# A change to a kernel

A Trainium2 kernel in Tile. Each change is traced through the code before it is run; then its result is given, and at the end why.

## The inputs

The reference program's inputs, by name, type and shape:

~~~text
x: float32 [16, 192, 64, 64]
L0_conv_m0: float32 [192, 3, 1]
L0_conv_m1: float32 [192, 3, 3]
L0_conv_m2: float32 [192, 3, 3]
L0_conv_m3: float32 [192, 1, 3]
L0_conv_b0: float32 [192, 3, 1]
L0_conv_b1: float32 [192, 3, 1]
L0_conv_b2: float32 [192, 3, 1]
L0_conv_b3: float32 [192, 1, 1]
L0_conv_f0: float32 [192, 3, 1]
L0_conv_f1: float32 [192, 3, 1]
L0_conv_f2: float32 [192, 3, 1]
L1_conv_W: float32 [192, 960]
L1_conv_b: float32 [192]
L2_conv_x_proj_weight: float32 [4, 38, 192]
L2_conv_dt_projs_weight: float32 [4, 192, 6]
L2_conv_dt_projs_bias: float32 [4, 192]
L2_conv_A_logs: float32 [768, 16]
L2_conv_Ds: float32 [768]
L3_conv_w3: float32 [192, 1, 3, 3]
L3_conv_w5: float32 [192, 1, 5, 5]
L3_conv_wh: float32 [192, 1, 1, 7]
L3_conv_wv: float32 [192, 1, 7, 1]
L3_conv_pw: float32 [192, 192]
L3_conv_gamma: float32 [192]
L3_conv_beta: float32 [192]
~~~

## The kernel

This version passes the check below. Parts that the changes do not touch are left out, as marked.

~~~python
from contextlib import ExitStack
import numpy as np
import concourse.bass as bass
import concourse.tile as tile
from concourse import mybir
from concourse.bass import ds
from concourse.masks import make_identity
from concourse._compat import with_exitstack
F32 = mybir.dt.float32
BF16 = mybir.dt.bfloat16
AF = mybir.ActivationFunctionType
ALU = mybir.AluOpType
AX = mybir.AxisListType
PSUM = bass.MemoryType.PSUM
DRAM = bass.MemoryType.DRAM
P = 128
C = 192
NT = 3
HW = 64
L = HW * HW
BLOCKS = [(0, 0), (1, 0), (0, 1), (1, 1), (2, 1), (1, 2), (2, 2)]
INTO = [[(n, ji) for n, (ji, jo) in enumerate(BLOCKS) if jo == j] for j in range(NT)]
NG = 6
GR = 96
K, N, R = 4, 16, 6
LC = 1024
NC_ = L // LC
ORDER = (1, 3, 0, 2)
RD = 2 * R
LATE = 4
TAPS = [(3, 0), (3, 6), (0, 3), (6, 3)] + [(y, x) for y in range(1, 6) for x in range(1, 6)]
PE_TAPS = 7
GP_TAPS = 8
class _InOrder:
    def __init__(self, tc, engine):
        self._tc, self._engine = tc, engine
    def __getattr__(self, name):
        call = getattr(self._engine, name)
        def run(*args, **kw):
            return self._tc.keep_in_program_order(call(*args, **kw))
        return run
class _Engines:
    def __init__(self, tc, in_order):
        nc = tc.nc
        of = (lambda e: _InOrder(tc, e)) if in_order else (lambda e: e)
        self.pe, self.act, self.dve = of(nc.tensor), of(nc.scalar), of(nc.vector)
        self.gps, self.sp = of(nc.gpsimd), of(nc.sync)
        self._in_order, self._table = in_order, None
    def table(self, *names):
        if self._in_order and self._table not in names:
            self._table = names[0]
            self.act.preload_act_table_set(names[0])
TANH = "exp_and_others"
SOFTPLUS = "softplus"
SIGMOID = "sigmoid_and_others"
@with_exitstack
def conv_preact_kernel(ctx: ExitStack, tc: tile.TileContext, a: dict):
# ... lines 58 to 60 left out
    npair = x_in.shape[0]
    def row_tiles(ap):
        return ap.rearrange("(j p) l -> p j l", p=P)
    dram = ctx.enter_context(tc.tile_pool(name="dram", bufs=1, space=DRAM))
    x1_d = dram.tile([NT * P, L], F32, name="x1_d")
    x3_d = dram.tile([npair, NT * P, L], F32, name="x3_d")
    z_d = dram.tile([npair, NT * P, L], F32, name="z_d")
    zstat_d = dram.tile([npair, P, NT * 2], F32, name="zstat_d")
    wm_d = dram.tile([P, NG, P + GR], F32, name="wm_d")
    wt_d = dram.tile([GR, NG, 2 * P], F32, name="wt_d")
    const = ctx.enter_context(tc.tile_pool(name="const", bufs=1))
    ident = const.tile([P, P], F32, name="ident")
    make_identity(nc, ident)
    BP = 96
    pick = const.tile([BP, 2 * N], BF16, name="pick")
    pick_mix = const.tile([BP, N, 2, 64], BF16, name="pick_mix")
# ... lines 77 to 84 left out
    def load(name, shape, pool=const):
        t = pool.tile(shape, F32, name="t_" + name, tag="t_" + name)
        nc.sync.dma_start(out=t, in_=a[name])
        return t
    grp = load("grp", [P, len(BLOCKS), P])
    dtw = const.tile([32 + RD, K, NT, P], F32, name="t_dtw")
    for r in (0, 32):
        nc.sync.dma_start(out=dtw[r : r + RD], in_=a["dtw"])
    dtb = load("dtb", [P, K, NT])
    a_neg = load("alog", [P, K, NT, N])
    dsk = load("dsk", [P, K, NT])
    b1c = load("b1c", [P, NT])
    wc = const.tile([P, NT, 7, 7], F32, name="wc")
    one_c = const.tile([P, 1], F32, name="one_c")
    minus_c = const.tile([P, 1], F32, name="minus_c")
    nc.vector.memset(one_c, 1.0)
    nc.vector.memset(minus_c, -1.0)
    skip = const.tile([P, NT, P], F32, name="skip")
    tf = const.tile([GR, 3, NG], F32, name="tf")
    sp0 = const.tile([GR, NG], F32, name="sp0")
    bias0 = const.tile([GR, NG, 2], F32, name="bias0")
    bias1 = const.tile([GR, NG, 2], F32, name="bias1")
    bias2 = const.tile([GR, NG, 2], F32, name="bias2")
    bias3 = const.tile([P, NT, 2], F32, name="bias3")
# ... lines 109 to 113 left out
    def exp_and_ln():
        tc.keep_in_program_order(nc.scalar.preload_act_table_set("natural_log_exp_and_others"))
    def softplus(o, v, pool, shape, bias=0.0):
        rows = shape[0]
        e = pool.tile([P] + shape[1:], F32, name="sp_e", tag="sp_e")[:rows]
        w1 = pool.tile([P] + shape[1:], F32, name="sp_w", tag="sp_w")[:rows]
        ln = pool.tile([P] + shape[1:], F32, name="sp_l", tag="sp_l")[:rows]
        nc.scalar.activation(e, v, AF.Abs, bias=bias)
        nc.scalar.activation(o, v, AF.Relu, bias=bias)
        nc.scalar.activation(e, e, AF.Exp, scale=-1.0)
        nc.scalar.activation(ln, e, AF.Ln, bias=1.0)
# ... lines 125 to 131 left out
    with tc.tile_pool(name="prep", bufs=1) as prep, tc.tile_pool(
        name="prep_ps", bufs=2, space=PSUM
    ) as pps:
# ... lines 135 to 141 left out
        w12 = prep.tile([GR, 2, NG, GR], F32, name="w12")
        w3 = prep.tile([GR, NG, 32], F32, name="w3")
# ... lines 144 to 160 left out
        for i, (src, dst) in enumerate(((bias0, bias1), (bias1, bias2))):
            for g in range(NG):
                pb = pps.tile([GR, 2], F32, name="pb", tag="pb")
# ... lines 164 to 167 left out
        for j in range(NT):
            pb3 = pps.tile([P, 2], F32, name="pb3", tag="pb3")
# ... lines 170 to 175 left out
        wm = prep.tile([P, NG, P + GR], F32, name="wm")
        wt = prep.tile([GR, NG, 2 * P], F32, name="wt")
        nc.vector.memset(wt[:, :, P : P + GR], 0.0)
        def product(name, m, n, left_t, right):
            o = prep.tile([P, P], F32, name=name, tag=name, bufs=2)[:m, :n]
            p = pps.tile([P, P], F32, name="prod", tag="prod")[:m, :n]
            nc.tensor.matmul(p, left_t, right, start=True, stop=True)
            nc.vector.tensor_copy(o, p)
            return o
        for g in range(NG):
# ... lines 186 to 188 left out
            into = prep.tile([GR, P], F32, name="into", tag="into", bufs=2)
# ... lines 190 to 214 left out
    class Made:
        def __init__(self, n):
            def d(name, shape, dtype=F32):
                return dram.tile(shape, dtype, name=f"{name}{n}")
            self.x2 = d("x2_d", [NT * P, L])
            self.b = d("b_d", [P, L])
            self.c = d("c_d", [P, L])
            self.dt = d("dt_d", [K * RD, L])
            self.bp = d("bp_d", [K, BP, L], BF16)
            self.cp = d("cp_d", [2 * 2 * N, L])
            self.dtp = d("dtp_d", [2 * RD, L])
            self.gm = const.tile([P, NT], F32, name=f"gm{n}")
            self.rstd = const.tile([P, NT], F32, name=f"rstd{n}")
    sets = [Made(n) for n in range(2)]
    def image(ap):
        return ap.rearrange("p (h w) -> p h w", w=HW)
    def columns(ap):
        return ap.rearrange("p (h w) -> p w h", w=HW)
    def normalise(eng, o, v, gm, rstd, j):
        eng.tensor_scalar(o, v, gm[:, j : j + 1], rstd[:, j : j + 1], ALU.subtract, ALU.mult)
    def on_scalar(E, o, v, less, rstd, j):
        E.act.activation(o, v, AF.Identity, bias=less[:, j : j + 1])
        E.act.activation(o, o, AF.Copy, scale=rstd[:, j : j + 1])
    class Banks:
        def __init__(self, pool, many):
            self._pool, self._turn, self._many = pool, 0, many
        def __call__(self, name, which=None):
            if which is None:
                which = self._turn = (self._turn + 1) % self._many
            return self._pool.tile([P, 512], F32, name=name, tag=f"ps{which}")
    def group_norm(E, st, stat, ps, gm, rstd):
        mv = stat.tile([P, NT, 2], F32, name="mv", tag="mv")
        mean = stat.tile([P, NT], F32, name="mean", tag="mean")
        d2 = stat.tile([P, NT], F32, name="d2", tag="d2")
        half = stat.tile([P, NT], F32, name="half", tag="half")
        E.dve.memset(half, -0.5)
        for j in range(NT):
            E.dve.bn_aggr(mv[:, j, :], st[:, j, :, :].rearrange("p c s -> p (c s)"))
        E.dve.tensor_copy(mean, mv[:, :, 0])
        def mean_of(src):
            s = ps("gn_sum")
            for jo in range(NT):
                for n, (b, ji) in enumerate(INTO[jo]):
                    E.pe.matmul(
                        s[:, jo : jo + 1],
                        grp[:, b, :],
                        src[:, ji : ji + 1],
                        start=(n == 0),
                        stop=(n == len(INTO[jo]) - 1),
                    )
                yield
            return s[:, :NT]
        s = yield from mean_of(mean)
        E.dve.tensor_scalar(gm, s, 1.0 / 6.0, None, ALU.mult)
        E.dve.tensor_tensor(d2, mean, gm, ALU.subtract)
        E.dve.tensor_tensor(d2, d2, d2, ALU.mult)
        E.dve.tensor_tensor(d2, d2, mv[:, :, 1], ALU.add)
        s = yield from mean_of(d2)
        E.dve.tensor_scalar(d2, s, 1.0 / 6.0, 1e-5, ALU.mult, ALU.add)
        E.gps.tensor_tensor(rstd, d2, half, ALU.pow)
    def front(i, o, E, ps, deep):
        with tc.tile_pool(name="f_st", bufs=1) as stat:
            sts = [stat.tile([P, NT, 8, 6], F32, name=f"fst{n}") for n in range(3)]
            gms = [stat.tile([P, NT], F32, name=f"fgm{n}") for n in range(2)]
            rstds = [stat.tile([P, NT], F32, name=f"frstd{n}") for n in range(2)]
            with tc.tile_pool(name="f0", bufs=3) as pool:
                got = {}
                def load(u):
                    if u < 4 * NT:
                        j, c = divmod(u, 4)
                        got[u] = pool.tile([P, 1024], F32, name="f0x")
                        E.sp.dma_start(
                            out=got[u], in_=row_tiles(x_in[i])[:, j, 1024 * c : 1024 * c + 1024]
                        )
                load(0)
                load(1)
                for u in range(4 * NT):
                    yield
                    load(u + 2)
                    j, c = divmod(u, 4)
                    x = got.pop(u)
                    for h in range(2):
                        E.dve.bn_stats(sts[0][:, j, 2 * c + h, :], x[:, 512 * h : 512 * h + 512])
            yield
            yield from group_norm(E, sts[0], stat, ps, gms[0], rstds[0])
            yield
            yield from layer0(i, E, ps, deep, sts[1], gms[0], rstds[0])
            yield from group_norm(E, sts[1], stat, ps, gms[1], rstds[1])
            yield
            yield from layer1(o, E, ps, deep, sts[2], gms[1], rstds[1])
            yield from group_norm(E, sts[2], stat, ps, o.gm, o.rstd)
            yield
            yield from project(o, E, ps)
            yield from split(o, E)
    def layer0(i, E, ps, deep, st, gm, rstd):
        with tc.tile_pool(name="l0w", bufs=1) as w_, tc.tile_pool(name="l0x", bufs=3) as xk, tc.tile_pool(
            name="l0", bufs=2
        ) as wk, tc.tile_pool(name="l0t", bufs=1) as tk:
            less = w_.tile([P, NT], F32, name="less")
            E.dve.tensor_scalar(less, gm, -1.0, None, ALU.mult)
            wm = w_.tile([P, NG, P + GR], F32, name="wms")
            wt = w_.tile([GR, NG, 2 * P], F32, name="wts")
            E.sp.dma_start(out=wm, in_=wm_d)
            E.sp.dma_start(out=wt, in_=wt_d)
            biases = (bias0, bias1, bias2)
            last = slice(GR, P)
            def stream(chunks, no):
                xs, xns, m0s, lus, tails = {}, {}, {}, {}, []
                def load(at):
                    if at < len(chunks):
                        ci = chunks[at]
                        j, c = divmod(ci, 8)
                        xs[ci] = xk.tile([P, 512], F32, name="l0_x", tag=f"l0_x{no}")
                        E.sp.dma_start(
                            out=xs[ci], in_=row_tiles(x_in[i])[:, j, 512 * c : 512 * c + 512]
                        )
                def norm(at):
                    if at < len(chunks):
                        ci = chunks[at]
                        xns[ci] = wk.tile([P, 512], F32, name="l0_xn", tag=f"l0_xn{no}")
                        on_scalar(E, xns[ci], xs[ci], less, rstd, ci // 8)
                units = [(ci, q) for ci in chunks for q in range(4)]
                def x_rows(u):
                    if u < len(units):
                        ci, q = units[u]
                        m0s[u] = wk.tile([P, 2, 512], F32, name="m0", tag=f"m0{no}")
                        for r in range(0, P, 32):
                            E.sp.dma_start(
                                out=m0s[u][r : r + 32, :, :],
                                in_=xns[ci][32 * q : 32 * q + 32, :]
                                .unsqueeze(1)
                                .to_broadcast([32, 2, 512]),
                            )
                def tanh(t, p, b, g, s, **kw):
                    E.table(TANH, SIGMOID)
                    E.act.activation(t, p, AF.Tanh, bias=biases[b][:, g, s : s + 1], **kw)
                def add(o, w, v):
                    E.pe.matmul(o, w, v, start=False, stop=True, skip_group_check=True)
                def out(ci, q, p, s):
                    rows = slice(32 * q, 32 * q + 32)
                    E.act.activation(
                        lus[ci][rows, s, :],
                        p[last, :],
                        AF.Identity,
                        bias=bias3[rows, ci // 8, s : s + 1],
                    )
                def tail(ci):
                    j, c = divmod(ci, 8)
                    lu, x = lus.pop(ci), xs.pop(ci)
                    sg = tk.tile([P, 512], F32, name="sg", tag=f"sg{no}")
                    E.gps.tensor_tensor(sg, lu[:, 0, :], lu[:, 1, :], ALU.add)
                    yield
                    yield
                    E.act.activation(sg, sg, AF.Sign)
                    yield
                    E.gps.tensor_tensor(lu, lu, sg.unsqueeze(1).to_broadcast([P, 2, 512]), ALU.mult)
                    yield
                    yield
                    E.table(SIGMOID)
                    E.act.activation(lu, lu, AF.Sigmoid, scale=-1.0)
                    yield
                    E.gps.tensor_tensor(sg, lu[:, 1, :], lu[:, 0, :], ALU.subtract)
                    yield
                    yield
                    E.act.activation(sg, sg, AF.Abs)
                    yield
                    yield
                    E.gps.tensor_scalar(sg, sg, 1e-6, None, ALU.max)
                    E.gps.tensor_tensor(x, x, sg, ALU.add)
                    yield
                    yield
                    E.dve.bn_stats(st[:, j, c, :], x)
                    E.sp.dma_start(out=row_tiles(x1_d)[:, j, 512 * c : 512 * c + 512], in_=x)
                def advance():
                    for g in list(tails):
                        if next(g, tails) is tails:
                            tails.remove(g)
                def first(u, s):
                    if u < len(units):
                        ci, q = units[u]
                        g = (4 * (ci // 8) + q) % NG
                        v = m0s[u][:GR, s, :]
                        tanh(v, v, 0, g, s, scale=sp0[:, g : g + 1])
                def close(before):
                    if before is not None:
                        ci, q, g, ba, t2 = before
                        for s in (1, 0):
                            add(ba[s], wt[:, g, P:], t2[:, s, :])
                            out(ci, q, ba[s], s)
                        if q == 3:
                            tails.append(tail(ci))
                load(0)
                load(1)
                yield "l0"
                norm(0)
                yield "l0"
                x_rows(0)
                yield "l0"
                for s in range(2):
                    first(0, s)
                yield "l0"
                before = None
                for u, (ci, q) in enumerate(units):
                    j, at = ci // 8, u // 4
                    g = (4 * j + q) % NG
                    advance()
                    m0 = m0s.pop(u)
                    if q == 0:
                        lus[ci] = wk.tile([P, 2, 512], F32, name="lu", tag=f"lu{no}")
                    close(before)
                    x_rows(u + 1)
                    yield "l0"
                    advance()
                    ba = [ps(f"p{s}", 2 * no + s) for s in range(2)]
                    t1 = tk.tile([GR, 2, 512], F32, name="t1", tag=f"t1{no}")
                    t2 = tk.tile([GR, 2, 512], F32, name="t2", tag=f"t2{no}")
                    for s in (1, 0):
                        E.pe.matmul(ba[s][:GR], wm[:, g, :GR], m0[:, s, :], start=True, stop=True)
                        tanh(t1[:, s, :], ba[s][:GR], 1, g, s)
                    if q == 1:
                        norm(at + 1)
                    if q == 3:
                        load(at + 2)
                        xns.pop(ci)
                    yield "l0"
                    for s in (1, 0):
                        advance()
                        E.pe.matmul(ba[s], wm[:, g, GR:], m0[:, s, :], start=True, stop=True)
                        add(ba[s], wt[:, g, :P], t1[:, s, :])
                        first(u + 1, s)
                        tanh(t2[:, s, :], ba[s][:GR], 2, g, s)
                        yield "l0"
                    before = ci, q, g, ba, t2
                close(before)
                while tails:
                    yield "l0"
                    advance()
                yield
            streams = [stream(list(range(n, 8 * NT, 3)), n) for n in range(3)] if deep else [
                stream(list(range(8 * NT)), 0)
            ]
            while streams:
                kind = None
                for g in list(streams):
                    kind = next(g, streams)
                    if kind is streams:
                        streams.remove(g)
                if streams:
                    yield kind
            yield
    def layer1(o, E, ps, deep, st, gm, rstd):
        with tc.tile_pool(name="l1w", bufs=1) as w_, tc.tile_pool(name="l1x", bufs=2) as xk, tc.tile_pool(
            name="l1r", bufs=6
        ) as rk:
            w1 = w_.tile([P, len(BLOCKS), 5, P], F32, name="w1s")
            E.sp.dma_start(out=w1, in_=a["w1"])
            xps, xrs, after = {}, {}, []
            def rows(c):
                return max(8 * c - 1, 0), min(8 * c + 9, HW)
            def load(c):
                if c < 8:
                    r0, r1 = rows(c)
                    xp = xps[c] = xk.tile([P, NT, 10, 66], F32, name="l1_xp")
                    E.gps.memset(xp[:, :, :, 0:1], 0.0)
                    E.gps.memset(xp[:, :, :, 65:66], 0.0)
                    if c == 0:
                        E.gps.memset(xp[:, :, 0, 1:65], 0.0)
                    if c == 7:
                        E.gps.memset(xp[:, :, 9, 1:65], 0.0)
                    for j in range(NT):
                        E.sp.dma_start(
                            out=xp[:, j, r0 - 8 * c + 1 : r1 - 8 * c + 1, 1:65],
                            in_=image(row_tiles(x1_d)[:, j, HW * r0 : HW * r1]),
                        )
            def load_r(c):
                if c < 8:
                    for j in range(NT):
                        xrs[c, j] = rk.tile([P, 512], F32, name="l1_xr")
                        E.sp.dma_start(
                            out=xrs[c, j], in_=row_tiles(x1_d)[:, j, 512 * c : 512 * c + 512]
                        )
            def norm(c, j):
                if c < 8:
                    r0, r1 = rows(c)
                    v = xps[c][:, j, r0 - 8 * c + 1 : r1 - 8 * c + 1, 1:65]
                    normalise(E.gps, v, v, gm, rstd, j)
            def done(c, jo, p):
                x = xrs.pop((c, jo))
                yield
                yield
                E.dve.scalar_tensor_tensor(x, p, b1c[:, jo : jo + 1], x, ALU.add, ALU.add)
                yield
                E.dve.bn_stats(st[:, jo, c, :], x)
                E.sp.dma_start(out=row_tiles(o.x2)[:, jo, 512 * c : 512 * c + 512], in_=x)
            def advance():
                for g in list(after):
                    if next(g, after) is after:
                        after.remove(g)
# ... lines 513 to 518 left out
            for c in range(8):
                at = 0
                for jo in range(NT):
                    p = ps("l1_p")
                    n, last = 0, 5 * len(INTO[jo]) - 1
                    for b, ji in INTO[jo]:
                        for s, (dy, dx) in enumerate(((0, 0), (0, 1), (0, -1), (1, 0), (-1, 0))):
                            E.pe.matmul(
# ... lines 527 to 541 left out
                            advance()
                    after.append(done(c, jo, p))
            while after:
                yield
                advance()
            yield
    def project(o, E, ps):
        with tc.tile_pool(name="pjw", bufs=1) as w_, tc.tile_pool(name="pjx", bufs=2) as xk:
            less = w_.tile([P, NT], F32, name="less")
            E.dve.tensor_scalar(less, o.gm, -1.0, None, ALU.mult)
            proj = w_.tile([P, NT, 2 * P + K * RD], F32, name="projs")
            E.sp.dma_start(out=proj, in_=a["proj"])
            xns = {}
            def load(c):
                if c < 8:
                    xns[c] = xk.tile([P, NT, 512], F32, name="pj_x")
                    for j in range(NT):
                        E.sp.dma_start(
                            out=xns[c][:, j, :],
                            in_=row_tiles(o.x2)[:, j, 512 * c : 512 * c + 512],
                        )
            load(0)
            yield
            for c in range(8):
# ... lines 566 to 570 left out
                for to, d0, m in ((o.b, 0, P), (o.c, P, P), (o.dt, 2 * P, K * RD)):
# ... lines 572 to 577 left out
                    r = xk.tile([P, 512], F32, name="pj_r", tag="pj_r")[:m]
# ... lines 579 to 581 left out
    def split(o, E):
        with tc.tile_pool(name="sp1", bufs=1) as one, tc.tile_pool(name="sp2", bufs=2) as two:
            nat = one.tile([P, L], F32, name="nat")
# ... lines 585 to 587 left out
            def load(m):
                if m < NC_:
                    bts[m] = two.tile([P, LC], F32, name="bt")
                    E.sp.dma_start(out=bts[m][64:128, :], in_=o.b[64:128, LC * m : LC * m + LC])
            def load_dt(m):
                if m < NC_:
                    dts[m] = one.tile([2 * RD, LC], F32, name="dtn")
                    E.sp.dma_start(
                        out=dts[m].rearrange("p (h w) -> p h w", w=LC // HW),
                        in_=image(o.dt[: 2 * RD, :])[:, :, 16 * m : 16 * m + 16],
                    )
# ... lines 599 to 602 left out
            for m in range(NC_):
                load(m + 1)
                cs = slice(LC * m, LC * m + LC)
                bt = bts.pop(m)
                ct = two.tile([P, LC], F32, name="ct")
                for rows, to in ((slice(0, 64), bt), (slice(64, 128), ct)):
                    E.act.copy(image(to[rows, :]), columns(nat[rows, :])[:, 16 * m : 16 * m + 16, :])
                    yield
                E.sp.dma_start(out=o.cp[:, cs], in_=ct[64:128, :])
                dt = one.tile([2 * RD, LC], F32, name="dtt")
                E.act.copy(image(dt), dts.pop(m).rearrange("p (h w) -> p w h", w=LC // HW))
                yield
                E.sp.dma_start(out=o.dtp[:, cs], in_=dt)
                load_dt(m + 1)
                for part in range(3):
                    h = one.tile([P, LC], BF16, name="part", tag=f"part{part}")
                    E.act.copy(h, bt)
                    if part < 2:
                        E.gps.tensor_tensor(bt, bt, h, ALU.subtract)
                    yield
                    for at, k in enumerate(ORDER):
                        E.sp.dma_start(
                            out=o.bp[k, 32 * part : 32 * part + 32, cs],
                            in_=h[32 * at : 32 * at + 32, :],
                        )
                yield
    def scans(i, o, st3, nxt):
        E = _Engines(tc, True)
        with ExitStack() as es:
            def pool(name, bufs, **kw):
                return es.enter_context(tc.tile_pool(name=name, bufs=bufs, **kw))
            one = pool("l2one", 1)
            two = pool("l2two", 2)
            hp = pool("l2h", 8)
            cp = pool("l2c", 4)
            sp_ = pool("l2s", 3)
            pb = pool("l2_pb", 2, space=PSUM)
            py = pool("l2_py", 1, space=PSUM)
            ps = Banks(pool("l2_ps", 1, space=PSUM), 2)
            X = one.tile([P, L], F32, name="X")
            Xt = one.tile([P, L], F32, name="Xt")
            todo = []
            for j in range(NT):
                for k in ORDER:
                    for m in range(NC_):
                        todo.append((j, k, (m if k < 2 else NC_ - 1 - m) * LC, m == 0))
            T = len(todo)
            total = T * N
            xns, xcs, state, bps, dts, made, ysum = {}, {}, {}, {}, {}, {}, {}
            cbs, dAs, pbs, hs = {}, {}, {}, {}
            def seq(t, k, at, n):
                v = image(t) if k % 2 == 0 else columns(t)
                return v[:, at // HW : (at + n) // HW, :]
            def load_bp(t):
                if t < T:
                    j, k, at, first = todo[t]
                    bps[t] = two.tile([BP, LC], BF16, name="bp")
                    E.sp.dma_start(out=bps[t], in_=o.bp[k, :, at : at + LC])
            def load_dt(t):
                if t < T:
                    j, k, at, first = todo[t]
                    dts[t] = one.tile([32 + RD, 512], F32, name="dt")
                    src, r = (o.dtp, RD * (k // 2)) if k % 2 else (o.dt, RD * (2 + k // 2))
                    for h in range(2):
                        E.sp.dma_start(
                            out=dts[t][32 * h : 32 * h + RD, :],
                            in_=src[r : r + RD, at + 512 * h : at + 512 * h + 512],
                        )
            def load_xn(j):
                if j < NT:
                    xns[j] = one.tile([P, L], F32, name="xn")
                    E.sp.dma_start(out=xns[j], in_=row_tiles(o.x2)[:, j, :])
            def norm_xn(j):
                if j < NT:
                    normalise(E.dve, xns[j], xns[j], o.gm, o.rstd, j)
            def load_xc(t):
                if t < T and todo[t][1] == 0:
                    j, k, at, first = todo[t]
                    xcs[t] = one.tile([P, LC], F32, name="xc")
                    E.sp.dma_start(out=xcs[t], in_=row_tiles(o.x2)[:, j, at : at + LC])
            def load_c(s):
                t, n = divmod(s, N)
                j, k, at, first = todo[t]
                cb = cbs[s] = cp.tile([P, LC], F32, name="cb")
                src, row = (o.c, 64 + 16 * k) if k % 2 == 0 else (o.cp, 16 * (k - 1))
                for b, rows in {
                    0: ((0, slice(0, P)),),
                    1: ((0, slice(0, 64)), (1, slice(64, P))),
                    2: ((1, slice(0, P)),),
                }[j]:
                    r = row + N * b + n
                    E.sp.dma_start(
                        out=cb[rows, :],
                        in_=src[r : r + 1, at : at + LC].to_broadcast([rows.stop - rows.start, LC]),
                    )
            def step_rest(t):
                j, k, at, first = todo[t]
                dt = dts.pop(t)
                v = py.tile([P, LC], F32, name="v", tag="ysum")
                for h in range(2):
                    rows = slice(32 * h, 32 * h + RD)
                    E.pe.matmul(
                        v[:, 512 * h : 512 * h + 512],
                        dtw[rows, k, j, :],
                        dt[rows, :],
                        start=True,
                        stop=True,
                    )
                delta = two.tile([P, LC], F32, name="delta")
                E.table(SOFTPLUS)
                E.act.activation(delta, v, AF.Softplus, bias=dtb[:, k, j : j + 1])
                yield
                du = two.tile([P, LC], F32, name="du")
                E.gps.tensor_tensor(image(du), image(delta), seq(xns[j], k, at, LC), ALU.mult)
                made[t] = delta, du
            def decay(s):
                t, n = divmod(s, N)
                j, k, at, first = todo[t]
                dA = dAs[s] = two.tile([P, LC], F32, name="dA")
                E.table(TANH)
                E.act.activation(dA, made[t][0], AF.Exp, scale=a_neg[:, k, j, n : n + 1])
            def spread(s):
                t, n = divmod(s, N)
                j, k, at, first = todo[t]
                pbt = pbs[s] = pb.tile([P, LC], F32, name="pbt")
                w = [
                    pick[:, n : n + 1].to_broadcast([BP, P]),
                    pick_mix[:, n, :, :].rearrange("p a b -> p (a b)"),
                    pick[:, N + n : N + n + 1].to_broadcast([BP, P]),
                ][j]
                for c in range(LC // 512):
                    cs = slice(512 * c, 512 * c + 512)
                    E.pe.matmul(pbt[:, cs], w, bps[t][:, cs], start=True, stop=True)
            def product(s):
                E.dve.tensor_tensor(pbs[s], made[s // N][1], pbs[s], ALU.mult)
            def scan(s):
                t, n = divmod(s, N)
                j, k, at, first = todo[t]
                if (j, k) not in state:
                    state[j, k] = sp_.tile([P, N], F32, name="state")
                dA, pbt, cb = dAs.pop(s), pbs.pop(s), cbs.pop(s)
                back = k >= 2
                flip = slice(None, None, -1) if back else slice(None)
                h = hs[s] = hp.tile([P, LC], F32, name="h")
                v = state[j, k][:, n : n + 1]
                E.dve.tensor_tensor_scan(
                    h[:, flip], dA[:, flip], pbt[:, flip], 0.0 if first else v, ALU.mult, ALU.add
                )
                E.act.copy(v, h[:, 0:1] if back else h[:, LC - 1 : LC])
                E.gps.tensor_tensor(h, h, cb, ALU.mult)
                if n % 4 == 1:
                    E.gps.dma_start(out=h, in_=hs[s - 1], accum_op=ALU.add)
            def add_up(s):
                t, n = divmod(s, N)
                if s < 0 or n % 4 == 0:
                    return
                j, k, at, first = todo[t]
                h = hs.pop(s)
                if n % 4 == 1:
                    hs.pop(s - 1)
                to = (Xt if k % 2 else X)[:, at : at + LC]
                if n == 1:
                    ysum[t] = py.tile([P, LC], F32, name="ysum", tag="ysum")
                    for c in range(LC // 512):
                        cs = slice(512 * c, 512 * c + 512)
                        if k == 0:
                            v = xns[j][:, at + 512 * c : at + 512 * c + 512]
                            E.pe.matmul(ysum[t][:, cs], ident, xcs[t][:, cs], start=True, stop=False)
                            E.pe.matmul(ysum[t][:, cs], skip[:, j, :], v, start=False, stop=False)
                        elif k != ORDER[0]:
                            E.pe.matmul(ysum[t][:, cs], ident, to[:, cs], start=True, stop=False)
                for c in range(LC // 512):
                    cs = slice(512 * c, 512 * c + 512)
                    E.pe.matmul(
                        ysum[t][:, cs],
                        ident,
                        h[:, cs],
                        start=(n == 1 and k == ORDER[0]),
                        stop=(n == N - 1),
                    )
                if n == N - 1:
                    E.act.copy(to, ysum[t])
            def finish(j):
                for c in range(4):
                    x = X[:, 1024 * c : 1024 * c + 1024]
                    eng = E.gps if j < NT - 1 else E.dve
                    eng.tensor_tensor(
                        image(x), image(x), columns(Xt)[:, 16 * c : 16 * c + 16, :], ALU.add
                    )
                    yield
                    for h in range(2 * c, 2 * c + 2):
                        E.dve.bn_stats(st3[:, j, h, :], X[:, 512 * h : 512 * h + 512])
                yield
                E.sp.dma_start(out=row_tiles(x3_d[i])[:, j, :], in_=X)
            load_xn(0)
            load_dt(0)
            load_bp(0)
            norm_xn(0)
            for _ in step_rest(0):
                pass
            load_dt(1)
            for s in range(2):
                load_c(s)
                decay(s)
                spread(s)
            fr = front(*nxt, E, ps, False) if nxt is not None else iter(())
            kind = None
            fin = iter(())
            gstep = iter(())
            for s in range(total):
                t, n = divmod(s, N)
                j, k, at, first = todo[t]
                if s + 2 < total:
                    load_c(s + 2)
                if n == 2:
# ... lines 818 to 820 left out
                if n == 6:
                    load_xc(t + 1)
                product(s)
                scan(s)
                if s + 2 < total:
                    decay(s + 2)
                    spread(s + 2)
                if (t + 2) % (K * NC_) == 0 and n == 14:
                    load_xn(j + 1)
                if (t + 1) % (K * NC_) == 0 and n == 5:
                    norm_xn(j + 1)
                if n > 4:
                    next(fin, None)
                if n == 3:
                    add_up(s - LATE)
                    if s >= LATE and (s - LATE + 1) % (K * NC_ * N) == 0:
                        fin = finish(j - 1)
                    gstep = step_rest(t + 1) if t + 1 < T else iter(())
                    next(gstep, None)
                elif n == 8:
                    next(gstep, None)
                if kind == "l0":
                    for _ in range({0: 2, 3: 0, 5: 0}.get(n, 1)):
                        kind = next(fr, None) if kind == "l0" else kind
                elif n not in (3, 5):
                    done = 0
                    while done < (1.99 if n % 4 == 0 else 0.99) and kind != "l0":
                        kind = next(fr, 1)
                        done += kind if isinstance(kind, float) else 1
                if n != 3:
                    add_up(s - LATE)
            for s in range(total - LATE, total):
                add_up(s)
            for g in (finish(NT - 1), fr):
                for _ in g:
                    pass
    def layer3(i, st3):
        E = _Engines(tc, False)
        with tc.tile_pool(name="l3s", bufs=1) as stat, tc.tile_pool(name="l3x", bufs=1) as xk, tc.tile_pool(
            name="l3w", bufs=1
        ) as w_, tc.tile_pool(name="l3", bufs=2) as wk, tc.tile_pool(
            name="l3_pt", bufs=2, space=PSUM
        ) as pt, tc.tile_pool(name="l3_pz", bufs=4, space=PSUM) as pz:
            S = HW + 6
            xp = xk.tile([P, NT, S, S], F32, name="xp")
            inside = slice(3, 3 + HW)
            for j in range(NT):
                nc.sync.dma_start(
                    out=xp[:, j, inside, inside], in_=image(row_tiles(x3_d[i])[:, j, :])
                )
            pw = load("pw", [P, len(BLOCKS), P], w_)
            diag = w_.tile([P, NT, PE_TAPS, P], F32, name="diag")
# ... lines 873 to 881 left out
            gm = stat.tile([P, NT], F32, name="gm")
            rstd = stat.tile([P, NT], F32, name="rstd")
            banks = lambda name: pz.tile([P, 512], F32, name=name, tag="ps")
            for _ in group_norm(E, st3, stat, banks, gm, rstd):
                pass
            for j in range(NT):
                v = xp[:, j, inside, inside]
                normalise(nc.vector, v, v, gm, rstd, j)
            zst = stat.tile([P, NT, 8, 6], F32, name="zst")
            def window(j, c, rows, tap):
                return xp[:, j, c + tap[0] : c + tap[0] + rows, tap[1] : tap[1] + HW]
            def factor(j, tap):
                return wc[:, j, tap[0], tap[1] : tap[1] + 1]
            own = PE_TAPS + GP_TAPS
            for c in range(4):
                ys = []
                for j in range(NT):
                    g = wk.tile([P, 1024], F32, name="l3_g")
                    for tap in TAPS[PE_TAPS:own]:
                        first = tap is TAPS[PE_TAPS]
                        m = g if first else wk.tile([P, 1024], F32, name="l3_m", bufs=3)
                        nc.scalar.activation(
                            image(m), window(j, 16 * c, 16, tap), AF.Copy, scale=factor(j, tap)
                        )
                        if not first:
                            nc.gpsimd.tensor_tensor(g, g, m, ALU.add)
                    ps = pt.tile([P, 1024], F32, name="l3_p")
# ... lines 909 to 926 left out
                    y = wk.tile([P, 1024], F32, name="l3_y", tag=f"l3_y{j}")
# ... lines 928 to 937 left out
                for jo in range(NT):
                    z = wk.tile([P, 1024], F32, name="z")
                    for h in range(2):
                        ps = pz.tile([P, 512], F32, name="zp", tag="ps")
# ... lines 942 to 954 left out
            zmv = stat.tile([P, NT, 2], F32, name="zmv")
# ... lines 956 to 958 left out
    def pair(i, q, more):
        with tc.tile_pool(name="st3", bufs=1) as p3:
            st3 = p3.tile([P, NT, 8, 6], F32, name="st3")
            scans(i, sets[q], st3, None if more is None else (more, sets[1 - q]))
            layer3(i, st3)
    with tc.tile_pool(name="f_ps", bufs=1, space=PSUM) as ps:
        for _ in front(0, sets[0], _Engines(tc, False), Banks(ps, 8), True):
# ... lines 966 to 968 left out
    with tc.tile_pool(name="fin", bufs=1) as fin, tc.tile_pool(
        name="fin_ps", bufs=1, space=PSUM
    ) as fps:
        same = load("same", [P, NT, NT, P], fin)
        gamma = load("gamma", [P, NT], fin)
        beta = load("beta", [P, NT], fin)
        zs = fin.tile([P, npair, NT, 2], F32, name="zs")
# ... lines 976 to 978 left out
        acc = fin.tile([P, NT], F32, name="acc")
        mean = fin.tile([P, NT], F32, name="zmean")
        dev = fin.tile([P, npair, NT], F32, name="dev")
        scale = fin.tile([P, NT], F32, name="scale")
        shift = fin.tile([P, NT], F32, name="shift")
        half = fin.tile([P, NT], F32, name="mhalf")
        nc.vector.memset(half, -0.5)
        def over_images(src):
            nc.vector.tensor_reduce(acc, src.rearrange("p i j -> p j i"), AX.X, ALU.add)
            ps = fps.tile([P, NT], F32, name="over", tag="over")
# ... lines 989 to 1011 left out
        with tc.tile_pool(name="last", bufs=2) as lp:
            for i in range(npair):
                for j in range(NT):
                    z = lp.tile([P, L], F32, name="zl")
                    r = lp.tile([P, L], F32, name="rl")
# ... lines 1017 to 1023 left out
def _rows(v):
    v = np.concatenate([v, v]).reshape((NT, P) + v.shape[1:])
    return np.ascontiguousarray(np.moveaxis(v, 0, 1))
def _blocks(m):
    full = np.zeros((2 * C, 2 * C) + m.shape[2:], np.float32)
    full[:C, :C] = m
    full[C:, C:] = m
    return np.stack(
        [full[ji * P : (ji + 1) * P, jo * P : (jo + 1) * P] for ji, jo in BLOCKS], axis=1
    )
def _groups(v):
    return np.ascontiguousarray(v.reshape(NG, 32, 3).transpose(2, 1, 0).reshape(GR, NG))
# ... lines 1036 to 1065 left out
        of = slice(b * C, (b + 1) * C)
# ... lines 1067 to 1088 left out
    same = (row[:, None] == row[None, :]).astype(f).reshape(NT, P, NT, P)
    o["same"] = same.transpose(1, 0, 2, 3)
    return {k: np.ascontiguousarray(t) for k, t in o.items()}
def kernel(**inputs):
# ... lines 1093 to 1099 left out
    for name, t in arrays.items():
        aps[name[3:]] = nc.dram_tensor(
            name, t.shape, mybir.dt.from_np(t.dtype), kind="ExternalInput"
        ).ap()
    aps["out"] = nc.dram_tensor("out_0", shape, F32, kind="ExternalOutput").ap()
# ... lines 1105 to 1109 left out
~~~

## The check

Each version is built for the chip and then run in the instruction-level simulator with its race detector on. The run must end, and the outputs must be finite and agree with the reference within bounds. A version can fail by a data race, a semaphore race, a deadlock, NaN or inf, wrong values, a read of memory that it has not written, or a refusal by the build. The simulator fills memory that was never written with NaN and refuses most reads of bytes that still belong to an earlier tile. Tile gives a tile its slot at its first write; tiles of one tag take their slots in the order in which the code first writes them, while other ready work may be reordered; a deadlock over slots is found when the kernel is built. The race detector takes semaphore waits and drains, with what follows from them, as order. Queue order serves between TensorE's matmuls and transposes, except in the row-tile case below; on another engine it does not order a compute instruction's write after an earlier compute instruction's read, whatever the distance. It also counts as data races, when nothing orders them, two engines on one PSUM bank and 32-partition quadrant, reads included; two matmuls from different row tiles of one tiling mode into one bank and quadrant; and two Pool instructions in which different Q7 cores both read or both write the same 16 partitions, the cores being counted from each operand's start partition. A wait on an engine's compute instruction covers its earlier compute instructions. Most reads of SBUF or PSUM bytes last written under another tensor's name are refused, padding included.

## Change 1, to the kernel above

~~~diff
--- before.py
+++ after.py
@@ -45,13 +45,23 @@
         of = (lambda e: _InOrder(tc, e)) if in_order else (lambda e: e)
         self.pe, self.act, self.dve = of(nc.tensor), of(nc.scalar), of(nc.vector)
         self.gps, self.sp = of(nc.gpsimd), of(nc.sync)
+        self._later = []
         self._in_order, self._table = in_order, None
+    def later(self, call):
+        if self._in_order:
+            self._later.append(call)
+        else:
+            call()
+    def between(self):
+        for call in self._later:
+            call()
+        self._later.clear()
     def table(self, *names):
         if self._in_order and self._table not in names:
             self._table = names[0]
             self.act.preload_act_table_set(names[0])
 TANH = "exp_and_others"
-SOFTPLUS = "softplus"
+SOFTPLUS = "natural_log_exp_and_others"
 SIGMOID = "sigmoid_and_others"
 @with_exitstack
 def conv_preact_kernel(ctx: ExitStack, tc: tile.TileContext, a: dict):
@@ -293,8 +303,12 @@
                     load(u + 2)
                     j, c = divmod(u, 4)
                     x = got.pop(u)
-                    for h in range(2):
-                        E.dve.bn_stats(sts[0][:, j, 2 * c + h, :], x[:, 512 * h : 512 * h + 512])
+                    def stats(x=x, j=j, c=c):
+                        for h in range(2):
+                            E.dve.bn_stats(
+                                sts[0][:, j, 2 * c + h, :], x[:, 512 * h : 512 * h + 512]
+                            )
+                    E.later(stats)
             yield
             yield from group_norm(E, sts[0], stat, ps, gms[0], rstds[0])
             yield
@@ -381,10 +395,11 @@
                     yield
                     E.gps.tensor_scalar(sg, sg, 1e-6, None, ALU.max)
                     E.gps.tensor_tensor(x, x, sg, ALU.add)
-                    yield
-                    yield
-                    E.dve.bn_stats(st[:, j, c, :], x)
+                    for _ in range(3):
+                        yield
+                    E.later(lambda: E.dve.bn_stats(st[:, j, c, :], x))
                     E.sp.dma_start(out=row_tiles(x1_d)[:, j, 512 * c : 512 * c + 512], in_=x)
+                    yield
                 def advance():
                     for g in list(tails):
                         if next(g, tails) is tails:
@@ -504,8 +519,9 @@
                 yield
                 E.dve.scalar_tensor_tensor(x, p, b1c[:, jo : jo + 1], x, ALU.add, ALU.add)
                 yield
-                E.dve.bn_stats(st[:, jo, c, :], x)
+                E.later(lambda: E.dve.bn_stats(st[:, jo, c, :], x))
                 E.sp.dma_start(out=row_tiles(o.x2)[:, jo, 512 * c : 512 * c + 512], in_=x)
+                yield
             def advance():
                 for g in list(after):
                     if next(g, after) is after:
@@ -634,6 +650,7 @@
             one = pool("l2one", 1)
             two = pool("l2two", 2)
             hp = pool("l2h", 8)
+            da = pool("l2a", 3)
             cp = pool("l2c", 4)
             sp_ = pool("l2s", 3)
             pb = pool("l2_pb", 2, space=PSUM)
@@ -710,7 +727,7 @@
                     )
                 delta = two.tile([P, LC], F32, name="delta")
                 E.table(SOFTPLUS)
-                E.act.activation(delta, v, AF.Softplus, bias=dtb[:, k, j : j + 1])
+                E.act.activation(delta, v, AF.Exp, bias=dtb[:, k, j : j + 1]); E.act.activation(delta, delta, AF.Ln, bias=1.0)
                 yield
                 du = two.tile([P, LC], F32, name="du")
                 E.gps.tensor_tensor(image(du), image(delta), seq(xns[j], k, at, LC), ALU.mult)
@@ -718,7 +735,7 @@
             def decay(s):
                 t, n = divmod(s, N)
                 j, k, at, first = todo[t]
-                dA = dAs[s] = two.tile([P, LC], F32, name="dA")
+                dA = dAs[s] = da.tile([P, LC], F32, name="dA")
                 E.table(TANH)
                 E.act.activation(dA, made[t][0], AF.Exp, scale=a_neg[:, k, j, n : n + 1])
             def spread(s):
@@ -790,8 +807,11 @@
                         image(x), image(x), columns(Xt)[:, 16 * c : 16 * c + 16, :], ALU.add
                     )
                     yield
-                    for h in range(2 * c, 2 * c + 2):
-                        E.dve.bn_stats(st3[:, j, h, :], X[:, 512 * h : 512 * h + 512])
+                    yield
+                    def stats(c=c):
+                        for h in range(2 * c, 2 * c + 2):
+                            E.dve.bn_stats(st3[:, j, h, :], X[:, 512 * h : 512 * h + 512])
+                    E.later(stats)
                 yield
                 E.sp.dma_start(out=row_tiles(x3_d[i])[:, j, :], in_=X)
             load_xn(0)
@@ -801,9 +821,10 @@
             for _ in step_rest(0):
                 pass
             load_dt(1)
+            for s in range(3):
+                decay(s)
             for s in range(2):
                 load_c(s)
-                decay(s)
                 spread(s)
             fr = front(*nxt, E, ps, False) if nxt is not None else iter(())
             kind = None
@@ -821,9 +842,11 @@
                 if n == 6:
                     load_xc(t + 1)
                 product(s)
+                E.between()
                 scan(s)
+                if s + 3 < total:
+                    decay(s + 3)
                 if s + 2 < total:
-                    decay(s + 2)
                     spread(s + 2)
                 if (t + 2) % (K * NC_) == 0 and n == 14:
                     load_xn(j + 1)
@@ -853,7 +876,8 @@
                 add_up(s)
             for g in (finish(NT - 1), fr):
                 for _ in g:
-                    pass
+                    E.between()
+            E.between()
     def layer3(i, st3):
         E = _Engines(tc, False)
         with tc.tile_pool(name="l3s", bufs=1) as stat, tc.tile_pool(name="l3x", bufs=1) as xk, tc.tile_pool(
~~~

### Trace

1. The diff in order.
- `_Engines` gains `_later`, `later` and `between`. Calls are queued when `in_order` is true and run at once otherwise.
- `SOFTPLUS` now names the table set with exp and ln.
- `front`: the `bn_stats` on `f0x` tiles (3 slots) go through `later`.
- `tail`: two yields become three, `bn_stats` goes through `later`, and a yield follows the DMA to `x1_d`. It touches tag `l0_x{no}` (3 slots).
- `done` in `layer1`: `bn_stats` is deferred and a yield is added (`l1_xr`, 6 slots).
- `dA` moves from `two` (2 slots) to `da` (3 slots, 4 KiB each).
- `step_rest`: Softplus becomes Exp, then Ln with bias 1.0, in `delta`.
- `finish`: one more yield per `c`, and deferred stats on `X`.
- `decay` runs three steps ahead. `E.between()` sits between `product` and `scan`, and in the closing loops.

2. Softplus: Exp writes `delta` from the PSUM tile `v`, then Ln computes ln(1 + e^x) in place. `dtb` is the same `[P,1]` bias. Both functions are in `natural_log_exp_and_others`, as the Trainium skill's ScalarE page lists. `decay` then calls `E.table(TANH)`, which reloads a set holding exp. Operands and values are in order.

3. Does `decay(s + 3)` find `made[t]`? It first asks for step t+1 at n=13. `made[t]` is set at n=8 by the second `next(gstep, None)`, which closes it. Slots of `dA`: decays 0, 1, 2 fill three, and `decay(3)` comes after `scan(0)`, whose read frees the first. The prologue's `decay(0..2)` follows the full `step_rest(0)`. The pool grows by 4 KiB net. The total cannot be formed, because parts of `const` and other lines are left out.

4. Stats in `front`: can `bn_aggr` be traced before the last deferred `bn_stats`? There are two `next(fr)` calls at n%4==0, none at 3 and 5, and one elsewhere. Call 1 stops at the first yield and call 13 queues stats for u=11. Cumulative calls: n=0 gives 1-2, n=1 gives 3, n=2 gives 4, n=4 gives 5-6, n=6 gives 7, n=7 gives 8, n=8 gives 9-10, n=9 gives 11, n=10 gives 12, n=11 gives 13, n=12 gives 14-15. `group_norm` starts in call 14, and `E.between()` at n=12 comes before it. The order holds. The last `x` is read after its pool `f0` has been left but before another front pool opens; whether the builder objects is not shown.

5. `f0x` slots: `load(u+2)` takes the slot of u-1 and may be traced before the stats on u-1. The load sits on SP and the stats on DVE. The stats follow `product(s+1)`, whose inputs come from `spread(s+1)` and `made`, all traced before the load. No circle forms there.

6. `finish`: with one call per step from n=5, add0 is at 5, stats0 is queued at 7, add1 at 7, add2 at 9, add3 at 11, stats3 at 13, and the DMA at 14. The flush at n=14 precedes the DMA call. The next `j` first writes `Xt` at n=3 of its second step, after add3. `c=c` binds each chunk, and `j` is fixed by the call. Nothing is lost here.

7. `done`: the last one queues its stats inside `while after`, and that call yields None, counting 1. The next removes it and yields at the end of `layer1`, counting 1. The following `bn_aggr` therefore falls in a later `s`, after `between`. The closure reads only `x`, `jo`, `c` of its own generator. The lines left out in `layer1` do not bear on this tail.

8. `tail`: where does its DMA now land relative to loads of the same tag? In `stream`, `close(before)` appends `tail(0)` at u=4 (at=1, q=0), after that unit's first `advance()`. Advances seen by the tail:
- u=4: #1, then #2 and #3 in the loop over `s`.
- u=5: #4 to #7.
- u=6: #8 to #11.
- u=7: #12 at the top, #13 before the matmuls; then `if q == 3: load(at + 2)`; then #14 and #15.

9. Yields of the tail before its DMA: two after the sum, one after Sign (3), two after the product (5), one after Sigmoid (6), two after the difference (8), two after Abs (10). Before the change there were two more, 12, so the DMA was traced at advance #13, just ahead of `load(3)`. With `for _ in range(3)` there are 13, so the DMA comes at #14, just after `load(3)`.

10. Slots of `l0_x0`, from `tc.tile_pool(name="l0x", bufs=3)`: `load(0)` and `load(1)` take two, and `load(2)` at u=3 takes the third. `load(3)` at u=7 needs the slot of chunk 0. That slot is free only after every access of `x`, including `E.sp.dma_start(out=row_tiles(x1_d)..., in_=x)`, the DMA now traced at #14.

11. Could SP issue the output first? Within `scans`, `E = _Engines(tc, True)`, and `_InOrder` passes each SP call to `keep_in_program_order`. `load(3)` stands ahead of the output DMA on SP. In that kept order, the held load blocks what follows. The load waits for the slot, the slot waits for the output DMA, and the output DMA stands behind the load. The circle depends on no timing.

12. Is the other front affected? `front(0, ..., _Engines(tc, False), ..., True)` is not kept in order, and its output can be placed ahead of the load. The circle needs the in-order front, `front(*nxt, E, ps, False)`, with at least two pairs. `pair` and the `(more, sets[1 - q])` argument exist for that; its call lines are left out. The added yield after the DMA only lengthens the tail. The deferred `bn_stats` alone would not close a circle, being on DVE.

13. Weighing: table, decay, `front`, `finish` and `done` changes hold on the printed lines. Space and the read past the end of pool `f0` stay minor doubts. The third yield in `tail` moves the store of chunk 0 behind the load that needs its slot, on one ordered queue, on every schedule. The forecast is a deadlock over slots of `l0_x0`, found when the kernel is built.

Verdict before the run: it deadlocks (chance of passing: 8 in 100).

### Result

The version deadlocked.

~~~text
DeadlockException: Deadlock detected!
Tile l0_x_5625 (needed by I-5626, InstDMACopy from kernel.py::40) is waiting for a slot of tag 'l0_x0' of pool 'l0x' (bufs=3); all of that tag's slots are held by l0_x_4844, l0_x_4846, l0_x_5243.
If the tiles on a line above must be live at the same time, raise bufs= for their tag or give some of them another tag.
  line 1129, in kernel: with tile.TileContext(nc) as tc:
~~~

## Trying a fix

Steps 8 to 11 found this: `l0_x_5625`, written by I-5626, is `load(3)`'s tile; `l0_x_4844`, `l0_x_4846` and `l0_x_5243` are chunks 0 to 2, holding all three `l0_x0` slots. The third yield alone puts chunk 0's store behind that load; the repair tried here traces the store first.

~~~diff
--- before.py
+++ after.py
@@ -396,5 +396,5 @@
                     E.gps.tensor_scalar(sg, sg, 1e-6, None, ALU.max)
                     E.gps.tensor_tensor(x, x, sg, ALU.add)
-                    for _ in range(3):
+                    for _ in range(2):
                         yield
                     E.later(lambda: E.dve.bn_stats(st[:, j, c, :], x))
~~~

The store returns to advance #13, ahead of `load(3)`; later chunks keep that spacing. The deferred `bn_stats` is still traced after the load, but on DVE, behind products whose inputs precede it. `f0x` has the same pattern and is not named in the message. The trailing yield still leaves a flush before `group_norm`. Left are a space total that cannot be formed, the last read after pool `f0` closes, and races the deadlock hid. Chance of passing: 79 in 100.

The patched version passed the check.

The pass confirms that the third yield before the `x1_d` store closed the circle, and that space and the last read after pool `f0` hold in the check; the patched version was not run on a chip. The patch cures the fault. It gives up only the added yield ahead of the store and its stats; the deferral stays. Moving `load(at + 2)` below the loop over `s` is another place.

## Why change 1 failed

The deciding rule joins two facts: `_InOrder` keeps SP calls in program order, and a load that reuses a slot of `l0x` waits for every access of the tile that holds it. Each such access on SP has to be traced ahead of the load. One on another engine, such as the deferred `bn_stats`, may be traced after it if nothing it waits for stands behind the load. In the passing kernel 12 yields before the store put it at advance 13, just ahead of `load(3)`, and so protected these lines.

On a chip. The build stops while the instructions are being ordered, so no program exists and nothing reaches a chip.

The trace in hindsight. The forecast was right. Steps 8 to 11 decided it, and their counts hold. Step 12 rested on left-out call lines for a second pair; the line `kernel.py::40` in the message, which fits the `keep_in_program_order` call of `_InOrder`, settles that the in-order front was built. Both doubts of step 13 close in the check: the patched version keeps the third `dA` slot and still queues the last `bn_stats` of `f0` in the call that leaves the pool.

To carry over. When a yield is added before an access of a rotated tile on an engine kept in program order, count the advances up to the load that reuses its slot. If that load is on the same engine, the access must still be traced ahead of it.
